# A change to a kernel

A Trainium2 kernel in raw Bass. Each change is traced through the code before it is run; then its result is given, and at the end why.

## The inputs

The reference program's inputs, by name, type and shape:

~~~text
x: float32 [1, 256, 512]
ctx_1024: float32 [1, 25088, 512]
L0_xattn_Wq: float32 [128, 512]
L0_xattn_bq: float32 [128]
L0_xattn_Wk: float32 [128, 512]
L0_xattn_bk: float32 [128]
L0_xattn_Wv: float32 [512, 512]
L0_xattn_bv: float32 [512]
L0_attn_W_kv_down: float32 [512, 128]
L0_attn_W_k_up: float32 [128, 512]
L0_attn_W_v_up: float32 [128, 512]
L0_attn_W_q: float32 [512, 512]
L0_attn_W_q_rope: float32 [512, 32]
L0_attn_W_k_rope: float32 [128, 32]
L0_attn_W_o: float32 [512, 512]
L0_ffn_gate_w: float32 [8, 512]
L0_ffn_wg: float32 [8, 512, 128]
L0_ffn_wu: float32 [8, 512, 128]
L0_ffn_wd: float32 [8, 128, 512]
~~~

## The kernel

This version passes the check below. Parts that the changes do not touch are left out, as marked.

~~~python
from contextlib import ExitStack
import concourse.bass as bass
from concourse import mybir
ALU = mybir.AluOpType
ACT = mybir.ActivationFunctionType
F32 = mybir.dt.float32
F32R = mybir.dt.float32r
BF16 = mybir.dt.bfloat16
U32 = mybir.dt.uint32
AX_X = mybir.AxisListType.X
P = 128
T = 256
D = 512
TILE = 2048
EPS = 1e-5
class Queues:
    def __init__(self, nc, ctx):
        self.nc, self.ctx = nc, ctx
        self.lists = {e: [] for e in ("sync", "scalar", "vector", "gpsimd", "tensor")}
        self.sems, self.count, self.seen = {}, {}, {}
    def put(self, eng, fn, waits=(), sig=None, inc=1):
        for m in waits:
            sem, value = m
            if self.seen.get((eng, sem), 0) < value:
                self.seen[(eng, sem)] = value
                self.lists[eng].append(("wait", self.sems[sem], value))
        if sig is None:
            self.lists[eng].append(("do", fn, None, 0))
            return None
        if sig not in self.sems:
            self.sems[sig] = self.ctx.enter_context(self.nc.semaphore("s_" + sig))
            self.count[sig] = 0
        self.count[sig] += inc
        self.lists[eng].append(("do", fn, self.sems[sig], inc))
        return sig, self.count[sig]
    def dma(self, eng, dst, src, sig, waits=()):
        return self.put(eng, lambda e: e.dma_start(dst, src), waits, sig, 16)
    def play(self, eng, e):
        for item in self.lists[eng]:
            if item[0] == "wait":
                e.wait_ge(item[1], item[2])
            else:
                ins = item[1](e)
                if item[2] is not None:
                    ins.then_inc(item[2], item[3])
def program(nc, x, ctxn, ctxt, wkt, wqt, wvt, bqk, bv, kvd, kup, vup, wq, qrope, krope, wo, gate, wg, wu, wd,
            cossin, ident, mask, sel, iota, out):
    NB = ctxn.shape[0] // D
    SC = 1.0 / float(P) ** 0.5
    with ExitStack() as ctx:
        q = Queues(nc, ctx)
        put, dma = q.put, q.dma
        def sb(name, shape, dt=F32):
            return ctx.enter_context(nc.sbuf_tensor(name, shape, dt))
        ps = [ctx.enter_context(nc.psum_tensor(f"ps{i}", [P, 1024], F32)) for i in range(4)]
        def bank(i):
            return ps[i // 2][:, 512 * (i % 2):512 * (i % 2) + 512]
        bqk_s = sb("bqk_s", [P, 2])
        id_s = sb("id_s", [P, P])
        x_s = sb("x_s", [P, 2, D])
        h_s = sb("h_s", [P, 2, D])
        hT = sb("hT", [P, 4, T])
        st = sb("st", [P, 64])
        sq = sb("sq", [1, 8])
        zacc = sb("zacc", [P, 1024])
        zcol = sb("zcol", [P, 2])
        zsum = sb("zsum", [P, T])
        wz = sb("wz", [P, 512], BF16)
        one_s = sb("one_s", [P, 1])
        wv_s = sb("wv_s", [P, 4, D])
        bv_s = sb("bv_s", [P, D])
        kvd_s = sb("kvd_s", [P, 4, P])
        kup_s = sb("kup_s", [P, D])
        vup_s = sb("vup_s", [P, D])
        wq_s = sb("wq_s", [P, 4, D])
        qr_s = sb("qr_s", [P, 4, P])
        kr_s = sb("kr_s", [P, P])
        wo_s = sb("wo_s", [P, 4, D])
        gate_s = sb("gate_s", [P, 4, P])
        cs_s = sb("cs_s", [64, T])
        mk_s = sb("mk_s", [P, 2, P], BF16)
        sel_s = sb("sel_s", [P, 1024], BF16)
        io_s = sb("io_s", [P, 8])
        raw = ExitStack()
        wd_s = raw.enter_context(nc.sbuf_tensor("wd_s", [P, 8, D], F32))
        stream = ExitStack()
        def sm(name, shape, dt=F32):
            return stream.enter_context(nc.sbuf_tensor(name, shape, dt))
# ... lines 89 to 104 left out
        stream.close()
        wg_s = raw.enter_context(nc.sbuf_tensor("wg_s", [P, 4, 8, P], F32))
        wu_s = raw.enter_context(nc.sbuf_tensor("wu_s", [P, 4, 8, P], F32))
        raw.close()
        wdl = sb("wdl", [P, 8, D], F32R)
        wgl = sb("wgl", [P, 4, 8, P], F32R)
        wul = sb("wul", [P, 4, 8, P], F32R)
        wgh = sb("wgh", [P, 4, 8, P], F32R)
        wuh = sb("wuh", [P, 4, 8, P], F32R)
        sm_s = sb("sm_s", [P, 12, 16])
        aT = sb("aT", [P, 4, T])
        lg = sb("lg", [P, 2, 8])
        mx = sb("mx", [P, 2, 8])
        ix = sb("ix", [P, 2, 8], U32)
        ixf = sb("ixf", [P, 2])
        oh = sb("oh", [P, 2, 8])
        ohT = sb("ohT", [P, T], BF16)
        att = ExitStack()
        def sa(name, shape, dt=F32):
            return att.enter_context(nc.sbuf_tensor(name, shape, dt))
        qa = sa("qa", [P, 16, T])
        vz = sa("vz", [P, 2, 16, P])
        ka = sa("ka", [P, 8, T])
        ckv = sa("ckv", [P, T])
        rt = sa("rt", [32, 6, T])
        w_s = [sa(f"w{i}", [P, 512]) for i in range(3)]
        wT = [sa(f"wT{i}", [P, 512]) for i in range(3)]
        att.close()
        wdh = sb("wdh", [P, 8, D], F32R)
        hTh = sb("hTh", [P, 4, T], F32R)
        hTl = sb("hTl", [P, 4, T], F32R)
        rg = [sb(f"rg{i}", [P, T]) for i in range(2)]
        g2 = [sb(f"g2{i}", [P, T]) for i in range(2)]
        g3 = [sb(f"g3{i}", [P, T]) for i in range(2)]
        it = [sb(f"it{i}", [P, T]) for i in range(2)]
        ith = [sb(f"ith{i}", [P, T], F32R) for i in range(3)]
# ... lines 141 to 143 left out
        DX = [dma("sync", x_s[:, r, :], xr[:, r, :], f"dx{r}") for r in range(2)]
        DWK = dma("scalar", wk_s[:], wkt, "dwk")
        DID = dma("scalar", id_s[:], ident, "did")
        wq0 = zf
        DBK = dma("scalar", bqk_s[:], bqk, "dbk")
        DWQ = dma("scalar", wq0[:, 0:512], wqt, "dwq")
        ctn = ctxn.rearrange("(b p j) d -> b p (j d)", p=P, j=4)
        n_rd, t_rd, n_ld, t_ld = {}, {}, {}, {}
        def load_t(b):
            t_ld[b] = dma("sync", rawt[b % 2][:], ctxt[b], f"dt{b % 2}", t_rd.get(b - 2, ()))
        def load_n(b):
            n_ld[b] = dma("sync", rawn[b % 2][:], ctn[b], f"dn{b % 2}", n_rd.get(b - 2, ()))
        HALF = (slice(0, TILE // 2), slice(TILE // 2, TILE))
        T0 = [dma("sync", rawt[0][:, n], ctxt[0][:, n], f"dt0{'ab'[k]}") for k, n in enumerate(HALF)]
        load_t(1)
        load_n(0)
        load_n(1)
        def layernorm(src, rows, psb, psfree=(), parts=None):
            marks = []
            WARM.append(put("scalar", lambda e: e.activation(sq[0:1, 1:2], sq[0:1, 0:1], ACT.Sqrt), [SQ0, *WARM], "lnw"))
            f = []
            def col(r, k, n=1):
                return st[:, 32 * r + k:32 * r + k + n]
            at = {}
            steps = [
                lambda r: put("vector", lambda e: e.bn_stats(col(r, 0, 6), src[:, r, :]), rows(r), "ln"),
                lambda r: put("vector", lambda e: e.bn_aggr(col(r, 8, 2), col(r, 0, 6)), [at[r]], "ln"),
                lambda r: put("vector", lambda e: e.tensor_scalar(col(r, 12), col(r, 9), EPS, None, ALU.add), [at[r]], "ln"),
                lambda r: put("scalar", lambda e: e.activation(col(r, 14), col(r, 12), ACT.Sqrt), [at[r]], "lnq"),
                lambda r: put("vector", lambda e: e.reciprocal(col(r, 16), col(r, 14)), [at[r]], "ln"),
                lambda r: put("vector", lambda e: e.scalar_tensor_tensor(
                    out=col(r, 18), in0=col(r, 12), scalar=col(r, 16), in1=col(r, 14), op0=ALU.mult, op1=ALU.add),
                    [at[r]], "ln"),
                lambda r: put("vector", lambda e: e.tensor_scalar(col(r, 20), col(r, 18), 0.5, None, ALU.mult), [at[r]], "ln"),
                lambda r: put("vector", lambda e: e.reciprocal(col(r, 22), col(r, 20)), [at[r]], "ln"),
                lambda r: put("vector", lambda e: e.tensor_scalar(h_s[:, r, :], src[:, r, :], col(r, 8), col(r, 22),
                                                                  ALU.subtract, ALU.mult), [at[r]], "lnh"),
            ]
            turns = [(k, r) for r in range(2) for k in range(len(steps))]
            for k, r in turns:
                at[r] = steps[k](r)
            for r in range(2):
                for k in range(4):
                    w = [at[r], DID] + (list(psfree) if k == 0 else [])
                    m = put("tensor", lambda e, r=r, k=k: e.transpose(bank(psb + r)[:, k * P:(k + 1) * P],
                                                                      h_s[:, r, k * P:(k + 1) * P], id_s[:]),
                            w, "lnt" if k == 3 else None)
                f.append(m)
            for r in range(2):
                t = bank(psb + r).rearrange("p (c n) -> p c n", c=4)
                n = slice(r * P, r * P + P)
                if parts:
                    hi = put("scalar", lambda e, t=t, n=n: e.activation(parts[0][:, :, n], t, ACT.Copy), [f[r]], "lne_h")
                    marks.append(put("vector", lambda e, t=t, n=n: e.tensor_tensor(
                        parts[1][:, :, n], t, parts[0][:, :, n], ALU.subtract), [hi], "lne_l"))
                    marks.append(put("scalar", lambda e, t=t, n=n: e.activation(hT[:, :, n], t, ACT.Copy),
                                     [marks[-1]], "lne_a"))
                elif r == 0:
                    marks.append(put("scalar", lambda e, t=t, n=n: e.activation(hT[:, :, n], t, ACT.Copy), [f[r]], "lne_a"))
                else:
                    marks.append(put("vector", lambda e, t=t, n=n: e.tensor_copy(hT[:, :, n], t), [f[r]], "lne_v"))
            return marks
        Th, Tl, Nh, Nl, KP, KPH, KPL, S, ZF, ZH, ZL, AV, ZA = ({} for _ in range(13))
        def split_t(b):
            before = [KP[k] for k in (b - 2,) if k in KP]
            Th[b] = put("scalar", lambda e: e.activation(th[b % 2][:], rawt[b % 2][:], ACT.Copy),
                        [t_ld[b]] + before, "th")
            Tl[b] = put("vector", lambda e: e.tensor_tensor(tl[b % 2][:], rawt[b % 2][:], th[b % 2][:], ALU.subtract),
                        [t_ld[b], Th[b]] + before, "tl")
            t_rd[b] = [Th[b], Tl[b]]
            if b + 2 < NB:
                load_t(b + 2)
        def half_h(b, k, ld):
            Th[b, k] = Th[b] = put("scalar", lambda e: e.activation(th[b][:, HALF[k]], rawt[b][:, HALF[k]], ACT.Copy),
                                   [ld], "th")
        def half_l(b, k, ld):
            Tl[b, k] = Tl[b] = put("vector", lambda e: e.tensor_tensor(
                tl[b][:, HALF[k]], rawt[b][:, HALF[k]], th[b][:, HALF[k]], ALU.subtract), [ld, Th[b, k]], "tl")
            t_rd[b] = [Th[b], Tl[b]]
            if k == 1:
                load_t(b + 2)
        WZ = put("gpsimd", lambda e: e.memset(wz[:], 0.0), (), "wz")
# ... lines 226 to 228 left out
        ONE = put("gpsimd", lambda e: e.memset(one_s[:], 1.0), (), "pz")
        SQ0 = put("vector", lambda e: e.memset(sq[:], 1.0), (), "sq0")
        WARM = [put("scalar", lambda e: e.activation(sq[0:1, 1:2], sq[0:1, 0:1], ACT.Sqrt), [SQ0], "lnw")]
        WKH = put("scalar", lambda e: e.activation(wkh[:], wk_s[:], ACT.Copy), [DWK], "wkh")
        def stat(k, n=2):
            return st[:, k:k + n]
# ... lines 235 to 254 left out
        WK = put("vector", lambda e: e.tensor_tensor(wkl[:], wk_s[:], wkh[:], ALU.subtract), [WKH], "wkl")
# ... lines 256 to 263 left out
        def split_n(b):
            Nh[b] = put("scalar", lambda e: e.activation(nh[b % 2][:], rawn[b % 2][:], ACT.Copy),
                        [n_ld[b]] + [AV[k] for k in (b - 2,) if k in AV], "nh")
            Nl[b] = put("vector", lambda e: e.tensor_tensor(nl[b % 2][:], rawn[b % 2][:], nh[b % 2][:], ALU.subtract),
                        [n_ld[b], Nh[b]] + [AV[k] for k in (b - 2,) if k in AV], "nl")
            n_rd[b] = [Nh[b], Nl[b]]
            if b + 2 < NB:
                load_n(b + 2)
        def keys(b, steps=range(3)):
            passes = [(wkh, th[b % 2]), (wkl, th[b % 2]), (wkh, tl[b % 2])]
            for i in steps:
                w, t = passes[i]
                for c in range(4):
                    tH, tL = Th.get((b, c // 2), Th[b]), Tl.get((b, c // 2), Tl[b])
                    wait = [WKH, tH] + [KPL[k] for k in (b - 2,) if k in KPL] if i == 0 else \
                        [WK] if i == 1 else [tL]
                    KP[b] = put("tensor", lambda e, w=w, t=t, c=c, i=i: e.matmul(
                        bank(b % 2), w[:, c * P:(c + 1) * P], t[:, c * 512:(c + 1) * 512],
                        start=(i == 0 and c == 0), stop=(i == 2 and c == 3)), wait, "kp" if (i, c) == (2, 3) else None)
        def key_parts(b):
            KPH[b] = put("scalar", lambda e: e.activation(kph[b % 2][:], bank(b % 2), ACT.Identity, bias=bqk_s[:, 1:2]),
                         [KP[b], DBK] + [S[k] for k in (b - 2,) if k in S], "kph")
            KPL[b] = put("vector", lambda e: e.scalar_tensor_tensor(
                out=kpl[b % 2][:], in0=bank(b % 2), scalar=bqk_s[:, 1:2], in1=kph[b % 2][:],
                op0=ALU.add, op1=ALU.subtract), [KPH[b]], "kpl")
        def scores(b):
            for j in range(4):
                o = bank(2 + j // 2)[:, T * (j % 2):T * (j % 2) + T]
                js = slice(j * P, (j + 1) * P)
                wait = [KPH[b], KPL[b], QP] + [ZF[k] for k in (b - 1,) if k in ZF]
                for i, (k, w) in enumerate([(kph, qph), (kph, qpl), (kpl, qph)]):
                    m = put("tensor", lambda e, o=o, js=js, k=k, w=w, i=i: e.matmul(
                        o, k[b % 2][:, js], w[:], start=(i == 0), stop=(i == 2)), wait,
                        "s" if (i == 2 and j % 2) else None)
                if j % 2:
                    S[b, j // 2] = m
            S[b] = m
        def weights(b):
            for g in range(2):
                gs = slice(512 * g, 512 * g + 512)
                m = put("scalar", lambda e, g=g, gs=gs: e.activation(zf[:, gs], bank(2 + g), ACT.Sigmoid, scale=SC),
                        [S[b, g]] + ([ZL[b - 1], ZA[b - 1]] if b else [QP_PE]), "zf")
            ZF[b] = m
            av = [AV[b - 2]] if b >= 2 else []
            ZH[b] = put("scalar", lambda e: e.activation(zh[b % 2][:], zf[:], ACT.Copy), [ZF[b]] + av, "zh")
            ZL[b] = put("vector", lambda e: e.tensor_tensor(zl[b % 2][:], zf[:], zh[b % 2][:], ALU.subtract), [ZH[b]] + av, "zl")
        def weight_sum(b):
            ZA[b] = put("vector", lambda e: e.tensor_tensor(zacc[:], zacc[:], zf[:], ALU.add),
                        [ZF[b], Z0] + ([ZA[b - 1]] if b else []), "za")
        def values(b, js=range(4)):
            n_h, n_l = nh[b % 2], nl[b % 2]
            passes = [(zh[b % 2], n_h), (zl[b % 2], n_h), (zh[b % 2], n_l)]
            for j in js:
                turns = [(r, i) for i in ((0, 2, 1) if b else (0, 1, 2)) for r in range(2)] if j == 0 else \
                    [(r, i) for r in range(2) for i in range(3)]
                for r, i in turns:
                    z, n = passes[i]
                    nH, nL = Nh.get((b, j // 2), Nh[b]), Nl.get((b, j // 2), Nl[b])
                    wait = {0: [ZH[b], nH], 1: [ZL[b]], 2: [nL]}[i]
                    AV[b] = put("tensor", lambda e, z=z, n=n, i=i, j=j, r=r: e.matmul(
                        bank(4 + r), z[:, j * T + r * P:j * T + r * P + P], n[:, j * D:(j + 1) * D],
                        start=(b == 0 and i == 0 and j == 0), stop=(b == NB - 1 and i == 2 and j == 3)),
                        wait, "av" if (j, r, i) == (3, 1, 2) else None)
        keys(0)
        for c in range(4):
            m = put("tensor", lambda e, c=c: e.matmul(bank(6)[:, 0:T], wq0[:, c * P:(c + 1) * P], hT[:, c, :],
                                                      start=(c == 0), stop=(c == 3)), hm + [DWQ], "qp" if c == 3 else None)
        QP_PE = m
        half_h(1, 0, t_ld[1])
        key_parts(0)
        QPH = put("scalar", lambda e: e.activation(qph[:], bank(6)[:, 0:T], ACT.Identity, bias=bqk_s[:, 0:1]),
                  [QP_PE, DBK], "qph")
        QP = put("vector", lambda e: e.scalar_tensor_tensor(
# ... lines 337 to 341 left out
        def first_n(k):
            n = HALF[k]
            Nh[0, k] = Nh[0] = put("scalar", lambda e: e.activation(nh[0][:, n], rawn[0][:, n], ACT.Copy), [n_ld[0]], "nh")
            Nl[0, k] = Nl[0] = put("vector", lambda e: e.tensor_tensor(
                nl[0][:, n], rawn[0][:, n], nh[0][:, n], ALU.subtract), [n_ld[0], Nh[0, k]], "nl")
            n_rd[0] = [Nh[0], Nl[0]]
            if k == 1:
                load_n(2)
        late = [(wv_s[:], wvt), (kvd_s[:], kvd), (wq_s[:], wq), (qr_s[:], qrope), (kr_s[:], krope), (kup_s[:], kup),
                (vup_s[:], vup), (wo_s[:], wo), (gate_s[:], gate), (wd_s[:, 0:4, :], wd[:, 0:4, :]),
                (wd_s[:, 4:8, :], wd[:, 4:8, :]), (cs_s[:], cossin), (mk_s[:], mask), (sel_s[:], sel),
                (io_s[:], iota), (bv_s[:], bv)]
        def parts_of(raw_w, hi, lo, marks, tag, eng="vector"):
            r_, h_, l_ = (w[:].rearrange("p a b c -> p (a b c)") if len(w.shape) == 4 else
                          w[:].rearrange("p a b -> p (a b)") for w in (raw_w, hi, lo))
            for k in range(4):
                n = slice(1024 * k, 1024 * k + 1024)
                m = put("scalar", lambda e, n=n: e.activation(h_[:, n], r_[:, n], ACT.Copy), marks, tag + "h")
                yield put(eng, lambda e, n=n: e.tensor_tensor(l_[:, n], r_[:, n], h_[:, n], ALU.subtract), [m],
                          tag + "l")
        for b in range(NB):
            if b == NB - 1:
                DWU = dma("sync", wu_s[:], wu, "dwu", t_rd[NB - 1] + t_rd[NB - 2])
                DWG = dma("sync", wg_s[:], wg, "dwg", n_rd[NB - 1] + n_rd[NB - 2])
            if b >= 2 and late:
                n = 1 if b < NB - 4 else len(late)
                for dst, src in late[:n]:
                    LATE = dma("sync", dst, src, "dlate")
                late = late[n:]
            if b < NB - 1:
                scores(b)
                weights(b)
# ... lines 374 to 379 left out
                split_n(b + 1)
                if b + 2 < NB:
                    split_t(b + 2)
            if b < NB - 2:
                values(b)
            if b == NB - 2:
                values(b, (0, 1))
                scores(b + 1)
                weights(b + 1)
                weight_sum(b + 1)
                values(b, (2, 3))
        ZS = put("vector", lambda e: e.tensor_reduce(zsum[:], zacc[:].rearrange("p (j n) -> p n j", j=4), AX_X, ALU.add),
                 [ZA[NB - 1]], "zs")
        wu_parts = parts_of(wu_s, wuh, wul, [DWU, KP[NB - 1]], "wu")
        next(wu_parts)
        next(wu_parts)
        values(NB - 1, (0, 1, 2))
        for r in range(2):
            m = put("tensor", lambda e, r=r: e.matmul(bank(0)[:, r:r + 1], zsum[:, r * P:r * P + P], one_s[:],
                                                      start=True, stop=True), [ZS, ONE, KPL[NB - 1]], "zs1" if r else None)
        values(NB - 1, (3,))
        ZR = put("vector", lambda e: e.tensor_copy(zcol[:], bank(0)[:, 0:2]), [m], "zr")
        LAST = AV[NB - 1]
        y_s = h_s
        yT = hT
        x1 = x_s
        ya = put("scalar", lambda e: e.activation(y_s[:, 0, :], bank(4), ACT.Copy), [LAST], "ya")
        yb = put("vector", lambda e: e.tensor_copy(y_s[:, 1, :], bank(5)), [LAST], "yb")
        XB = []
        for r in range(2):
            XB.append(put("vector", lambda e, r=r: e.scalar_tensor_tensor(
                out=x_s[:, r, :], in0=bv_s[:], scalar=zcol[:, r:r + 1], in1=x_s[:, r, :], op0=ALU.mult, op1=ALU.add),
                [ZR, LATE], "xb"))
        X1, XM = [], []
        YT = []
        for r in range(2):
            for k in range(4):
                f = put("tensor", lambda e, r=r, k=k: e.transpose(bank(6 + r)[:, k * P:(k + 1) * P],
                                                                  y_s[:, r, k * P:(k + 1) * P], id_s[:]),
                        [(ya, yb)[r]], "yt" if k == 3 else None)
            src = bank(6 + r).rearrange("p (c n) -> p c n", c=4)
            if r == 0:
                YT.append(put("scalar", lambda e, s=src: e.activation(yT[:, :, 0:P], s, ACT.Copy), [f], "yta"))
            else:
                YT.append(put("vector", lambda e, s=src: e.tensor_copy(yT[:, :, P:T], s), [f], "ytv"))
        for WUP in wu_parts:
            pass
        QZ = put("gpsimd", lambda e: e.memset(qa[:], 0.0), [LAST, KPL[NB - 1], Nl[NB - 1], ZL[NB - 1]], "pz2")
        OZ = put("gpsimd", lambda e: e.memset(ohT[:], 0.0), [ZA[NB - 1], QP], "pz2")
        VZ = put("gpsimd", lambda e: e.memset(vz[:], 0.0), [], "pz2")
        for r in range(2):
            for c in range(4):
                m = put("tensor", lambda e, r=r, c=c: e.matmul(
                    bank(2 + r), yT[:, c, r * P:(r + 1) * P], wv_s[:, c, :], start=(c == 0), stop=(c == 3)),
                    [YT[r], LATE, ZF[NB - 1]], "xp" if c == 3 else None)
            XM.append(m)
        def rows1(r):
            X1.append([put("vector", lambda e: e.tensor_tensor(x1[:, r, :], bank(2 + r), x_s[:, r, :], ALU.add),
                           [XM[r], XB[r]], "x1")])
            return X1[r]
        hm = layernorm(x1, rows1, 6, psfree=YT)
        for WGP in parts_of(wg_s, wgh, wgl, [DWG], "wg"):
            pass
        def project(psum, weights_of, what, sig, wait):
            for c in range(4):
                m = put("tensor", lambda e, c=c: e.matmul(psum, weights_of(c), what[:, c, :], start=(c == 0),
                                                          stop=(c == 3)), wait, sig if c == 3 else None)
            return m
        CK = project(bank(0)[:, 0:T], lambda c: kvd_s[:, c, :], hT, "ck", hm + [ZR, LATE])
        QR = project(bank(1)[:, 0:T], lambda c: qr_s[:, c, :], hT, "qr", [])
        CKV = put("scalar", lambda e: e.activation(ckv[:], bank(0)[:, 0:T], ACT.Copy), [CK], "ckv")
        KR = put("tensor", lambda e: e.matmul(bank(0)[:, 0:T], kr_s[:], ckv[:], start=True, stop=True), [CKV], "kr")
        KT, QT, VT = [], [], []
        for t in range(4):
            m = put("tensor", lambda e, t=t: e.matmul(ps[2][:, T * t:T * t + T], kup_s[:, P * t:P * t + P], ckv[:],
                                                      start=True, stop=True), [CKV, ya, yb], "k" if t % 2 else None)
            KT += [m] if t % 2 else []
        for t in range(4):
            m = project(ps[1][:, T * t:T * t + T], lambda c, t=t: wq_s[:, c, P * t:P * t + P], hT, "q", [X1[0][0], X1[1][0]])
            QT += [m] if t % 2 else []
        for r in range(2):
            VT.append(put("tensor", lambda e, r=r: e.matmul(bank(6 + r), ckv[:, r * P:r * P + P], vup_s[:],
                                                            start=True, stop=True), [CKV] + hm, "v"))
        def copies(n, psum, dst_of, marks, eng, sig):
            done = []
            for i in range(4):
                src = psum[32 * i:32 * i + 32, 512 * n:512 * n + 512].rearrange("p (t n) -> p t n", t=2)
                if eng[i] == "scalar":
                    done.append(put("scalar", lambda e, s=src, d=dst_of(i): e.activation(d, s, ACT.Copy), marks, sig + "a"))
                else:
                    done.append(put("vector", lambda e, s=src, d=dst_of(i): e.tensor_copy(d, s), marks, sig + "v"))
            return done
        def rotate(b, mark, base, dsts):
            put("vector", lambda e: e.tensor_tensor(rt[:, base, :], bank(b)[0:32, 0:T], cs_s[0:32, :],
                                                    ALU.mult), [mark], "rt")
            m = put("vector", lambda e: e.tensor_tensor(rt[:, base + 1, :], bank(b)[32:64, 0:T],
                                                        cs_s[32:64, :], ALU.mult), [], "rt")
            m = put("vector", lambda e: e.tensor_tensor(rt[:, base + 2, :], rt[:, base, :],
                                                        rt[:, base + 1, :], ALU.add), [m], "rt")
            src = rt[:, base + 2:base + 3, :].to_broadcast([32, 8, T])
            for d in dsts:
                k = put("vector", lambda e, d=d: e.tensor_copy(d, src), [m, QZ], "ro")
            return k
        QA, KA = [], []
        rotate(1, QR, 0, [qa[64 * u + 32:64 * u + 64, u::2, :] for u in range(2)])
        ROT = rotate(0, KR, 3, [ka[64 * u + 32:64 * u + 64, :, :] for u in range(2)])
        for n in range(2):
            KA.append(copies(n, ps[2], lambda i: ka[64 * (i % 2):64 * (i % 2) + 32, 4 * n + i // 2:4 * n + 4:2, :],
                             [KT[n]], ["scalar"] * 4, "ka"))
        for n in range(2):
            QA.append(copies(n, ps[1], lambda i: qa[64 * (i % 2):64 * (i % 2) + 32, 8 * n + i:8 * n + 8:4, :],
                             [QT[n], QZ], ["scalar", "vector", "scalar", "vector"], "qa"))
        for r in range(2):
            src = bank(6 + r).rearrange("p (t i d) -> p t i d", t=4, i=4)
            for i in range(4):
                VE = put("vector", lambda e, r=r, i=i, s=src: e.tensor_copy(
                    vz[:, r, i::4, 32 * i:32 * i + 32], s[:, :, i, :]), [VT[r], VZ], "ve")
        units = []
        for t in range(4):
            units += [(1, [4 * t, 4 * t + 1]), (1, [4 * t + 2, 4 * t + 3]), (0, [4 * t + i for i in range(4)])]
        NU = len(units)
        SS, NM, EX, SCD, TR, WT, PV, AE = ({} for _ in range(8))
        def u_scores(u):
            qt, heads = units[u]
            n = P * (qt + 1)
            for k, h in enumerate(heads):
                o = bank(u % 3)[:, n * k:n * k + n]
                wait = QA[h // 8] + KA[h // 8] + [ROT] + ([EX[u - 3]] if u >= 3 else [])
                put("tensor", lambda e, o=o, h=h, qt=qt, n=n: e.matmul(
                    o, qa[:, h, qt * P:qt * P + P], ka[:, h // 2, 0:n], start=True, stop=False), wait)
                SS[u] = put("tensor", lambda e, o=o, n=n: e.matmul(o[:, n - P:n], mk_s[:, 1, :], mk_s[:, 0, :],
                                                                   start=False, stop=True), [],
                            "ss" if h == heads[-1] else None)
        def u_soft(u):
            qt, heads = units[u]
            n, g = P * (qt + 1), len(heads)
            v = bank(u % 3).rearrange("p (g n) -> p g n", g=g)
            m = put("vector", lambda e: e.tensor_reduce(sm_s[:, u, 0:g], v, AX_X, ALU.max), [SS[u]], "mx")
            NM[u] = put("vector", lambda e: e.tensor_scalar(sm_s[:, u, 4:4 + g], sm_s[:, u, 0:g], -0.125, None,
                                                            ALU.mult), [m], "mx")
            for k in range(g):
                EX[u] = put("scalar", lambda e, k=k: e.activation(
                    w_s[u % 3][:, n * k:n * k + n], bank(u % 3)[:, n * k:n * k + n], ACT.Exp,
                    bias=sm_s[:, u, 4 + k:5 + k], scale=0.125, accum_out=sm_s[:, u, 8 + k:9 + k]),
                    [NM[u]] + ([TR[u - 3]] if u >= 3 else []), "ex")
        def u_scale(u):
            qt, heads = units[u]
            n, g = P * (qt + 1), len(heads)
            m = put("vector", lambda e: e.reciprocal(sm_s[:, u, 12:12 + g], sm_s[:, u, 8:8 + g]), [EX[u]], "rc")
            for k in range(g):
                SCD[u] = put("vector", lambda e, k=k: e.tensor_scalar(
                    w_s[u % 3][:, n * k:n * k + n], w_s[u % 3][:, n * k:n * k + n], sm_s[:, u, 12 + k:13 + k], None,
                    ALU.mult), [m], "sc")
        def u_trans(u):
            for k in range(4):
                TR[u] = put("tensor", lambda e, k=k: e.transpose(bank(3 + u % 3)[:, k * P:k * P + P],
                                                                 w_s[u % 3][:, k * P:k * P + P], id_s[:]),
                            [SCD[u], *QA[1], *KA[1]] + ([WT[u - 3]] if u >= 3 else []), "tr" if k == 3 else None)
        def u_evac(u):
            wait = [TR[u]] + ([PV[u - 3]] if u >= 3 else [])
            if u % 2:
                WT[u] = put("scalar", lambda e: e.activation(wT[u % 3][:], bank(3 + u % 3), ACT.Copy), wait, "wta")
            else:
                WT[u] = put("vector", lambda e: e.tensor_copy(wT[u % 3][:], bank(3 + u % 3)), wait, "wtv")
        def u_pv(u):
            qt, heads = units[u]
            t = heads[0] // 4
            o = bank(6 + t % 2)[:, qt * P:qt * P + P]
            jobs = [(h, kt) for h in heads for kt in range(qt + 1)]
            for n, (h, kt) in enumerate(jobs):
                first = n == 0 and u % 3 in (0, 2)
                last = n == len(jobs) - 1 and u % 3 in (1, 2)
                PV[u] = put("tensor", lambda e, n=n, h=h, kt=kt, f=first, l=last: e.matmul(
                    o, vz[:, kt, h, :], wT[u % 3][:, n * P:n * P + P], start=f, stop=l),
                    [WT[u], VE] + ([AE[t - 2]] if t >= 2 else []), "pv" if n == len(jobs) - 1 else None)
            if u % 3 == 2:
                AE[t] = put("scalar", lambda e, t=t: e.activation(aT[:, t, :], bank(6 + t % 2)[:, 0:T], ACT.Copy),
                            [PV[u]], "ae")
        for u in range(NU + 3):
            if u < NU:
                u_scores(u)
                u_soft(u)
            if 1 <= u <= NU:
                u_scale(u - 1)
            if 2 <= u < NU + 2:
                u_trans(u - 2)
                u_evac(u - 2)
            if u >= 3:
                u_pv(u - 3)
        wd_parts = parts_of(wd_s, wdh, wdl, [SS[NU - 1], LATE], "wd")
        next(wd_parts)
        next(wd_parts)
        X2, XM2 = [], []
        for r in range(2):
            for t in range(4):
                m = put("tensor", lambda e, r=r, t=t: e.matmul(bank(r), aT[:, t, r * P:r * P + P], wo_s[:, t, :],
                                                               start=(t == 0), stop=(t == 3)),
                        [AE[3], EX[NU - 1], EX[NU - 2], EX[NU - 3]], "wo" if t == 3 else None)
            XM2.append(m)
        def rows2(r):
            X2.append([put("vector", lambda e: e.tensor_tensor(x1[:, r, :], bank(r), x1[:, r, :], ALU.add),
                           [XM2[r]], "x2")])
            return X2[r]
        HP = layernorm(x1, rows2, 6, psfree=[AE[2], AE[3]], parts=(hTh, hTl))
        for WDP in wd_parts:
            pass
        GU, RG, IT, ITH, ITL, WD = ({} for _ in range(6))
        def experts_up(e_):
            for k, (wh, wl) in enumerate(((wgh, wgl), (wuh, wul))):
                n = 0
                for c in range(4):
                    for w, h in ((wh, hTh), (wh, hTl), (wl, hTh)):
                        n += 1
                        GU[e_] = put("tensor", lambda e, w=w, h=h, c=c, n=n, k=k: e.matmul(
                            bank(4 + e_ % 2)[:, k * T:k * T + T], w[:, c, e_, :], h[:, c, :], start=(n == 1),
                            stop=(n == 12)), [HP[0], HP[2], WGP, WUP] + ([IT[e_ - 2]] if e_ >= 2 else []),
                            "gu" if (k, n) == (1, 12) else None)
        def mid(e_):
# ... lines 598 to 601 left out
            a = put("vector", lambda e: e.scalar_tensor_tensor(out=g2[k][:], in0=b[:, 0:T], scalar=0.0, in1=rg[k][:],
                                                               op0=ALU.max, op1=ALU.mult), [RG[e_]], "g2")
            a = put("vector", lambda e: e.tensor_tensor(g3[k][:], b[:, T:2 * T], g2[k][:], ALU.mult), [a], "g2")
            IT[e_] = put("vector", lambda e: e.tensor_tensor(it[k][:], ps[e_ // 4][:, T * (e_ % 4):T * (e_ % 4) + T],
                                                             g3[k][:], ALU.mult),
                         [a, SEL] + ([ITH[e_ - 2]] if e_ >= 2 else []), "it")
            old = [WD[e_ - 3]] if e_ >= 3 else []
            ITH[e_] = put("scalar", lambda e: e.activation(ith[e_ % 3][:], it[k][:], ACT.Copy), [IT[e_]] + old, "ith")
            ITL[e_] = put("vector", lambda e: e.tensor_tensor(itl[e_ % 3][:], it[k][:], ith[e_ % 3][:], ALU.subtract),
                          [ITH[e_]] + old, "itl")
        def down(e_):
            for r in range(2):
                n = slice(r * P, r * P + P)
                for j, (i_, w) in enumerate(((ith, wdh), (ith, wdl), (itl, wdh))):
                    WD[e_] = put("tensor", lambda e, r=r, n=n, i_=i_, w=w, j=j: e.matmul(
                        bank(6 + r), i_[e_ % 3][:, n], w[:, e_, :], start=(e_ == 0 and j == 0),
                        stop=(e_ == 7 and j == 2)), [ITH[e_], ITL[e_], WDP] + HP, f"wd{r}" if j == 2 else None)
                if e_ == 7 and r == 0:
                    WD["first"] = WD[7]
        experts_up(0)
        for r in range(2):
            for c in range(4):
                LG = put("tensor", lambda e, r=r, c=c: e.matmul(bank(2)[:, P * r:P * r + P], hT[:, c, r * P:r * P + P],
                                                                gate_s[:, c, :], start=(c == 0), stop=(c == 3)),
                         HP, "lg" if (r, c) == (1, 3) else None)
        m = put("vector", lambda e: e.tensor_copy(lg[:], bank(2)[:, 0:2 * P].rearrange("p (r e) -> p r e", r=2)[:, :, 0:8]),
                [LG], "gt")
        for r in range(2):
            a = put("vector", lambda e, r=r: e.max(mx[:, r, :], lg[:, r, :]), [m], "gt")
            a = put("vector", lambda e, r=r: e.max_index(ix[:, r, :], mx[:, r, :], lg[:, r, :]), [a], "gt")
            a = put("vector", lambda e, r=r: e.tensor_copy(ixf[:, r:r + 1], ix[:, r, 0:1]), [a], "gt")
            OH = put("vector", lambda e, r=r: e.tensor_scalar(oh[:, r, :], io_s[:], ixf[:, r:r + 1], None,
# ... lines 634 to 639 left out
        for e_ in range(8):
            SEL = put("tensor", lambda e, e_=e_: e.matmul(ps[e_ // 4][:, T * (e_ % 4):T * (e_ % 4) + T],
# ... lines 642 to 650 left out
        OUT = []
        outr = out.rearrange("a (r p) d -> p (a r) d", p=P)
        for r in range(2):
            m = put("vector", lambda e, r=r: e.tensor_tensor(o_s[:, r, :], bank(6 + r), x1[:, r, :], ALU.add),
                    [WD["first"] if r == 0 else WD[7]], "o")
            OUT = dma("sync", outr[:, r, :], o_s[:, r, :], "dout", [m])
# ... lines 657 to 659 left out
        def _(e):
            q.play("sync", e)
        @block.scalar
        def _(e):
            q.play("scalar", e)
        @block.vector
        def _(e):
            q.play("vector", e)
        @block.gpsimd
        def _(e):
            q.play("gpsimd", e)
        @block.tensor
        def _(e):
            q.play("tensor", e)
def kernel(**inputs):
# ... lines 675 to 680 left out
    def chunked(w):
        return c(w.reshape(4, P, -1).transpose(1, 0, 2))
# ... lines 683 to 685 left out
    def swapped(w):
        s = np.concatenate([w[:, 16:], w[:, :16]], 1)
        return np.concatenate([w, s, w, s], 1)
# ... lines 689 to 695 left out
    arrays = {
# ... lines 697 to 719 left out
        "iota": c(np.tile(np.arange(8, dtype=np.float32), (P, 1))),
# ... lines 721 to 723 left out
    for name, a in arrays.items():
        feed[f"in_{name}"] = a
        args.append(nc.dram_tensor(f"in_{name}", a.shape, mybir.dt.from_np(a.dtype), kind="ExternalInput").ap())
    args.append(nc.dram_tensor("out_0", (1, T, D), F32, kind="ExternalOutput").ap())
# ... lines 728 to 731 left out
~~~

## The check

Each version is built for the chip and then run in the instruction-level simulator with its race detector on. The run must end, and the outputs must be finite and agree with the reference within bounds. A version can fail by a data race, a semaphore race, a deadlock, NaN or inf, wrong values, a read of memory that it has not written, or a refusal by the build. The simulator fills memory that was never written with NaN and refuses most reads of bytes that still belong to an earlier tile.

## Change 1, to the kernel above

~~~diff
--- before.py
+++ after.py
@@ -66,7 +66,7 @@
         zcol = sb("zcol", [P, 2])
         zsum = sb("zsum", [P, T])
         wz = sb("wz", [P, 512], BF16)
-        one_s = sb("one_s", [P, 1])
+        one_s = sb("one_s", [P, 32])
         wv_s = sb("wv_s", [P, 4, D])
         bv_s = sb("bv_s", [P, D])
         kvd_s = sb("kvd_s", [P, 4, P])
@@ -111,7 +111,7 @@
         wul = sb("wul", [P, 4, 8, P], F32R)
         wgh = sb("wgh", [P, 4, 8, P], F32R)
         wuh = sb("wuh", [P, 4, 8, P], F32R)
-        sm_s = sb("sm_s", [P, 12, 16])
+        sm_s = sb("sm_s", [P, 12, 8])
         aT = sb("aT", [P, 4, T])
         lg = sb("lg", [P, 2, 8])
         mx = sb("mx", [P, 2, 8])
@@ -122,13 +122,14 @@
         att = ExitStack()
         def sa(name, shape, dt=F32):
             return att.enter_context(nc.sbuf_tensor(name, shape, dt))
-        qa = sa("qa", [P, 16, T])
-        vz = sa("vz", [P, 2, 16, P])
+        qa = sa("qa", [P, 8, T])
+        v_s = sa("v_s", [P, 2, D])
+        rs = sa("rs", [P, D])
         ka = sa("ka", [P, 8, T])
         ckv = sa("ckv", [P, T])
         rt = sa("rt", [32, 6, T])
-        w_s = [sa(f"w{i}", [P, 512]) for i in range(3)]
-        wT = [sa(f"wT{i}", [P, 512]) for i in range(3)]
+        w_s = [sa(f"w{i}", [P, 512]) for i in range(4)]
+        wT = [sa(f"wT{i}", [P, 512]) for i in range(4)]
         att.close()
         wdh = sb("wdh", [P, 8, D], F32R)
         hTh = sb("hTh", [P, 4, T], F32R)
@@ -395,7 +396,7 @@
         next(wu_parts)
         values(NB - 1, (0, 1, 2))
         for r in range(2):
-            m = put("tensor", lambda e, r=r: e.matmul(bank(0)[:, r:r + 1], zsum[:, r * P:r * P + P], one_s[:],
+            m = put("tensor", lambda e, r=r: e.matmul(bank(0)[:, r:r + 1], zsum[:, r * P:r * P + P], one_s[:, 0:1],
                                                       start=True, stop=True), [ZS, ONE, KPL[NB - 1]], "zs1" if r else None)
         values(NB - 1, (3,))
         ZR = put("vector", lambda e: e.tensor_copy(zcol[:], bank(0)[:, 0:2]), [m], "zr")
@@ -424,9 +425,7 @@
                 YT.append(put("vector", lambda e, s=src: e.tensor_copy(yT[:, :, P:T], s), [f], "ytv"))
         for WUP in wu_parts:
             pass
-        QZ = put("gpsimd", lambda e: e.memset(qa[:], 0.0), [LAST, KPL[NB - 1], Nl[NB - 1], ZL[NB - 1]], "pz2")
-        OZ = put("gpsimd", lambda e: e.memset(ohT[:], 0.0), [ZA[NB - 1], QP], "pz2")
-        VZ = put("gpsimd", lambda e: e.memset(vz[:], 0.0), [], "pz2")
+        OZ = put("gpsimd", lambda e: e.memset(ohT[:], 0.0), [LAST, ZL[NB - 1], ZA[NB - 1]], "pz2")
         for r in range(2):
             for c in range(4):
                 m = put("tensor", lambda e, r=r, c=c: e.matmul(
@@ -478,95 +477,108 @@
                                                         rt[:, base + 1, :], ALU.add), [m], "rt")
             src = rt[:, base + 2:base + 3, :].to_broadcast([32, 8, T])
             for d in dsts:
-                k = put("vector", lambda e, d=d: e.tensor_copy(d, src), [m, QZ], "ro")
+                k = put("vector", lambda e, d=d: e.tensor_copy(d, src), [m], "ro")
             return k
         QA, KA = [], []
-        rotate(1, QR, 0, [qa[64 * u + 32:64 * u + 64, u::2, :] for u in range(2)])
+        rotate(1, QR, 0, [qa[64 * u + 32:64 * u + 64, :, :] for u in range(2)])
         ROT = rotate(0, KR, 3, [ka[64 * u + 32:64 * u + 64, :, :] for u in range(2)])
+        def slots(w, n, i):
+            return w[64 * (i % 2):64 * (i % 2) + 32, 4 * n + i // 2:4 * n + 4:2, :]
         for n in range(2):
-            KA.append(copies(n, ps[2], lambda i: ka[64 * (i % 2):64 * (i % 2) + 32, 4 * n + i // 2:4 * n + 4:2, :],
-                             [KT[n]], ["scalar"] * 4, "ka"))
+            KA.append(copies(n, ps[2], lambda i: slots(ka, n, i), [KT[n]], ["scalar"] * 4, "ka"))
         for n in range(2):
-            QA.append(copies(n, ps[1], lambda i: qa[64 * (i % 2):64 * (i % 2) + 32, 8 * n + i:8 * n + 8:4, :],
-                             [QT[n], QZ], ["scalar", "vector", "scalar", "vector"], "qa"))
-        for r in range(2):
-            src = bank(6 + r).rearrange("p (t i d) -> p t i d", t=4, i=4)
-            for i in range(4):
-                VE = put("vector", lambda e, r=r, i=i, s=src: e.tensor_copy(
-                    vz[:, r, i::4, 32 * i:32 * i + 32], s[:, :, i, :]), [VT[r], VZ], "ve")
-        units = []
-        for t in range(4):
-            units += [(1, [4 * t, 4 * t + 1]), (1, [4 * t + 2, 4 * t + 3]), (0, [4 * t + i for i in range(4)])]
-        NU = len(units)
-        SS, NM, EX, SCD, TR, WT, PV, AE = ({} for _ in range(8))
-        def u_scores(u):
-            qt, heads = units[u]
+            QA.append(copies(n, ps[1], lambda i: slots(qa, n, i), [QT[n]], ["scalar", "vector", "scalar", "vector"], "qa"))
+        put("scalar", lambda e: e.activation(sq[0:1, 3:4], sq[0:1, 0:1], ACT.Exp), [SQ0], "exw")
+        for r in range(2):
+            VE = put("vector", lambda e, r=r: e.tensor_copy(v_s[:, r, :], bank(6 + r)), [VT[r]], "ve")
+        pairs = []
+        for g in range(2):
+            pairs += [(g, 1, [8 * g + k for k in range(4)]), (g, 1, [8 * g + 4 + k for k in range(4)]),
+                      (g, 0, [8 * g + k for k in range(8)])]
+        NU = len(pairs)
+        SS, NM, EX, TR, WT, PV, AE = ({} for _ in range(7))
+        def sbank(p, u):
+            return bank(2 * (p % 2) + u)
+        def a_scores(p):
+            g, qt, heads = pairs[p]
             n = P * (qt + 1)
-            for k, h in enumerate(heads):
-                o = bank(u % 3)[:, n * k:n * k + n]
-                wait = QA[h // 8] + KA[h // 8] + [ROT] + ([EX[u - 3]] if u >= 3 else [])
-                put("tensor", lambda e, o=o, h=h, qt=qt, n=n: e.matmul(
-                    o, qa[:, h, qt * P:qt * P + P], ka[:, h // 2, 0:n], start=True, stop=False), wait)
-                SS[u] = put("tensor", lambda e, o=o, n=n: e.matmul(o[:, n - P:n], mk_s[:, 1, :], mk_s[:, 0, :],
-                                                                   start=False, stop=True), [],
-                            "ss" if h == heads[-1] else None)
-        def u_soft(u):
-            qt, heads = units[u]
-            n, g = P * (qt + 1), len(heads)
-            v = bank(u % 3).rearrange("p (g n) -> p g n", g=g)
-            m = put("vector", lambda e: e.tensor_reduce(sm_s[:, u, 0:g], v, AX_X, ALU.max), [SS[u]], "mx")
-            NM[u] = put("vector", lambda e: e.tensor_scalar(sm_s[:, u, 4:4 + g], sm_s[:, u, 0:g], -0.125, None,
-                                                            ALU.mult), [m], "mx")
-            for k in range(g):
-                EX[u] = put("scalar", lambda e, k=k: e.activation(
-                    w_s[u % 3][:, n * k:n * k + n], bank(u % 3)[:, n * k:n * k + n], ACT.Exp,
-                    bias=sm_s[:, u, 4 + k:5 + k], scale=0.125, accum_out=sm_s[:, u, 8 + k:9 + k]),
-                    [NM[u]] + ([TR[u - 3]] if u >= 3 else []), "ex")
-        def u_scale(u):
-            qt, heads = units[u]
-            n, g = P * (qt + 1), len(heads)
-            m = put("vector", lambda e: e.reciprocal(sm_s[:, u, 12:12 + g], sm_s[:, u, 8:8 + g]), [EX[u]], "rc")
-            for k in range(g):
-                SCD[u] = put("vector", lambda e, k=k: e.tensor_scalar(
-                    w_s[u % 3][:, n * k:n * k + n], w_s[u % 3][:, n * k:n * k + n], sm_s[:, u, 12 + k:13 + k], None,
-                    ALU.mult), [m], "sc")
-        def u_trans(u):
-            for k in range(4):
-                TR[u] = put("tensor", lambda e, k=k: e.transpose(bank(3 + u % 3)[:, k * P:k * P + P],
-                                                                 w_s[u % 3][:, k * P:k * P + P], id_s[:]),
-                            [SCD[u], *QA[1], *KA[1]] + ([WT[u - 3]] if u >= 3 else []), "tr" if k == 3 else None)
-        def u_evac(u):
-            wait = [TR[u]] + ([PV[u - 3]] if u >= 3 else [])
-            if u % 2:
-                WT[u] = put("scalar", lambda e: e.activation(wT[u % 3][:], bank(3 + u % 3), ACT.Copy), wait, "wta")
+            for i, h in enumerate(heads):
+                u, k = h % 2, i // 2
+                rows = slice(64 * u, 64 * u + 64)
+                put("tensor", lambda e, h=h, u=u, k=k, rows=rows, i=i: e.matmul(
+                    sbank(p, u)[:, n * k:n * k + n], qa[rows, h // 2, qt * P:qt * P + P], ka[rows, h // 2, 0:n],
+                    start=(i < 2), stop=False),
+                    [*QA[g], *KA[g], ROT] + ([EX[p - 2, u]] if p >= 2 else []))
+            c = 512 // n
+            for u in range(2):
+                o = sbank(p, u).rearrange("p (c n) -> p c n", c=c)[:, :, n - P:n]
+                SS[p, u] = put("tensor", lambda e, o=o: e.matmul(
+                    o, mk_s[:, 1, :], mk_s[:, 0:1, :].to_broadcast([P, c, P]), start=False, stop=True), [], "ss")
+        def a_max(p, u):
+            g, qt, heads = pairs[p]
+            c = 4 // (qt + 1)
+            k = 2 * p + u
+            v = sbank(p, u).rearrange("p (c n) -> p c n", c=c)
+            m = put("vector", lambda e: e.tensor_reduce(sm_s[:, k, 0:c], v, AX_X, ALU.max), [SS[p, u]], "mx")
+            NM[p, u] = put("vector", lambda e: e.tensor_scalar(sm_s[:, k, 4:4 + c], sm_s[:, k, 0:c], -0.125, None,
+                                                               ALU.mult), [m], "mx")
+        def a_exp(p, u):
+            g, qt, heads = pairs[p]
+            n, k, w = P * (qt + 1), 2 * p + u, w_s[2 * (p % 2) + u]
+            for c in range(512 // n):
+                EX[p, u] = put("scalar", lambda e, c=c: e.activation(
+                    w[:, n * c:n * c + n], sbank(p, u)[:, n * c:n * c + n], ACT.Exp,
+                    bias=sm_s[:, k, 4 + c:5 + c], scale=0.125), [NM[p, u]] + ([TR[p - 2, u]] if p >= 2 else []), "ex")
+        def a_trans(p, u):
+            for c in range(4):
+                TR[p, u] = put("tensor", lambda e, c=c: e.transpose(
+                    bank(4 + u)[:, c * P:c * P + P], w_s[2 * (p % 2) + u][:, c * P:c * P + P], id_s[:]),
+                    [EX[p, u], *KA[1]] + ([WT[p - 1, u]] if p else []), "tr" if c == 3 else None)
+        def a_evac(p, u):
+            wait = [TR[p, u]] + ([PV[p - 2]] if p >= 2 else [])
+            dst = wT[2 * (p % 2) + u]
+            if u == 0:
+                WT[p, u] = put("scalar", lambda e: e.activation(dst[:], bank(4 + u), ACT.Copy), wait, "wta")
             else:
-                WT[u] = put("vector", lambda e: e.tensor_copy(wT[u % 3][:], bank(3 + u % 3)), wait, "wtv")
-        def u_pv(u):
-            qt, heads = units[u]
-            t = heads[0] // 4
-            o = bank(6 + t % 2)[:, qt * P:qt * P + P]
-            jobs = [(h, kt) for h in heads for kt in range(qt + 1)]
-            for n, (h, kt) in enumerate(jobs):
-                first = n == 0 and u % 3 in (0, 2)
-                last = n == len(jobs) - 1 and u % 3 in (1, 2)
-                PV[u] = put("tensor", lambda e, n=n, h=h, kt=kt, f=first, l=last: e.matmul(
-                    o, vz[:, kt, h, :], wT[u % 3][:, n * P:n * P + P], start=f, stop=l),
-                    [WT[u], VE] + ([AE[t - 2]] if t >= 2 else []), "pv" if n == len(jobs) - 1 else None)
-            if u % 3 == 2:
-                AE[t] = put("scalar", lambda e, t=t: e.activation(aT[:, t, :], bank(6 + t % 2)[:, 0:T], ACT.Copy),
-                            [PV[u]], "ae")
-        for u in range(NU + 3):
-            if u < NU:
-                u_scores(u)
-                u_soft(u)
-            if 1 <= u <= NU:
-                u_scale(u - 1)
-            if 2 <= u < NU + 2:
-                u_trans(u - 2)
-                u_evac(u - 2)
-            if u >= 3:
-                u_pv(u - 3)
-        wd_parts = parts_of(wd_s, wdh, wdl, [SS[NU - 1], LATE], "wd")
+                WT[p, u] = put("vector", lambda e: e.tensor_copy(dst[:], bank(4 + u)), wait, "wtv")
+        def a_pv(p):
+            g, qt, heads = pairs[p]
+            for bk in (6, 7):
+                for kt in range(qt + 1):
+                    for i, h in enumerate(heads):
+                        u, t, d = h % 2, h // 4, 32 * (h % 4)
+                        c = (i // 2) * (qt + 1) + kt
+                        o = bank(bk)[d:d + 32, T * (t % 2) + qt * P:T * (t % 2) + qt * P + P]
+                        lhs = v_s[:, kt, 32 * h:32 * h + 32] if bk == 6 else one_s[:]
+                        last = (bk, kt, i) == (7, qt, len(heads) - 1)
+                        opens, closes = (p % 3, kt) == (0, 0), p % 3 == 2 and i >= 4
+                        m = put("tensor", lambda e, o=o, lhs=lhs, u=u, c=c, opens=opens, closes=closes: e.matmul(
+                            o, lhs, wT[2 * (p % 2) + u][:, c * P:c * P + P], start=opens, stop=closes),
+                            [WT[p, 0], WT[p, 1], VE, ONE] + ([AE[g - 1]] if g else []), "pv" if last else None)
+            PV[p] = m
+        def a_norm(g):
+            m = put("vector", lambda e: e.reciprocal(rs[:], bank(7)), [PV[3 * g + 2]], "rc")
+            AE[g] = put("vector", lambda e: e.tensor_tensor(
+                aT[:, 2 * g:2 * g + 2, :], bank(6).rearrange("p (t n) -> p t n", t=2),
+                rs[:].rearrange("p (t n) -> p t n", t=2), ALU.mult), [m], "ae")
+        for p in range(NU + 2):
+            if p < NU:
+                a_scores(p)
+                a_max(p, 0)
+                a_max(p, 1)
+            if 1 <= p <= NU:
+                a_trans(p - 1, 0)
+                a_trans(p - 1, 1)
+                a_evac(p - 1, 0)
+                a_evac(p - 1, 1)
+            if p < NU:
+                a_exp(p, 0)
+                a_exp(p, 1)
+            if p >= 2:
+                a_pv(p - 2)
+                if p % 3 == 1:
+                    a_norm((p - 2) // 3)
+        wd_parts = parts_of(wd_s, wdh, wdl, [SS[NU - 1, 1], LATE], "wd")
         next(wd_parts)
         next(wd_parts)
         X2, XM2 = [], []
@@ -574,13 +586,13 @@
             for t in range(4):
                 m = put("tensor", lambda e, r=r, t=t: e.matmul(bank(r), aT[:, t, r * P:r * P + P], wo_s[:, t, :],
                                                                start=(t == 0), stop=(t == 3)),
-                        [AE[3], EX[NU - 1], EX[NU - 2], EX[NU - 3]], "wo" if t == 3 else None)
+                        [AE[1], EX[NU - 2, 0], EX[NU - 2, 1]], "wo" if t == 3 else None)
             XM2.append(m)
         def rows2(r):
             X2.append([put("vector", lambda e: e.tensor_tensor(x1[:, r, :], bank(r), x1[:, r, :], ALU.add),
                            [XM2[r]], "x2")])
             return X2[r]
-        HP = layernorm(x1, rows2, 6, psfree=[AE[2], AE[3]], parts=(hTh, hTl))
+        HP = layernorm(x1, rows2, 6, psfree=[AE[1]], parts=(hTh, hTl))
         for WDP in wd_parts:
             pass
         GU, RG, IT, ITH, ITL, WD = ({} for _ in range(6))
~~~

### Trace

1. The diff, hunk by hunk.
 - `one_s` grows to `[P, 32]`.
 - `sm_s` shrinks to `[P, 12, 8]`.
 - `qa` is halved to 8 slots. `vz` is replaced by `v_s` and `rs`, and there are four `w_s` and four `wT`.
 - The `zs1` matmul takes `one_s[:, 0:1]`.
 - `QZ` and `VZ` go. `OZ` waits `[LAST, ZL, ZA]` and alone signals "pz2" in that block.
 - `rotate` loses `QZ`, and the `qa` destinations become `qa[64 * u + 32:64 * u + 64, :, :]`.
 - The `qa` copies use `slots`. An Exp warm-up signals "exw". `v_s` is copied from banks 6 and 7.
 - Attention is rewritten over six `pairs`: scores in banks 0 to 3, transposes in 4 and 5, products in 6, row sums in 7.
 - `wd_parts`, `wo` and the second `layernorm` get new marks.

2. Space. The `att` group was 16+16+8+1+6+6+6 = 59 KiB. It is now 8+4+2+8+1+6+8+8 = 45 KiB. The rest changes by about a hundred bytes, so the peak does not grow materially.

3. Is `qa` completely written without its memset? `slots(qa, n, i)` writes rows 0-31 or 64-95. For head h = 4(2n+tt)+i the slot is 4n+2tt+i//2 = h//2, and the rows start at 64(h%2). `rotate` writes rows 32-63 and 96-127 of all eight slots. Every byte that scores read has a writer, and the layout matches `ka`.

4. Do the new `qa` and `v_s` writes outrun the old stream data once `QZ` is gone? The first `rotate` waits `QR`. That follows `hm`, `X1`, `XM`, `YT`, `ya` or `yb`, and `LAST`. `LAST` follows matmuls that waited `Nl`, `ZL`, `ZH` and, through the scores, `KPL` and `QP`. `OZ` gets the same from `LAST`, plus `ZA` for the last vector read of `zf`. The exact stream layout is partly left out, but these waits cover the printed users.

5. Later reuse. `wdh` covers 16 KiB: `qa` at 0-8, `v_s` at 8-12, `rs` at 12-14, and the first 2 KiB of `ka`. The two early `next(wd_parts)` write bytes 0-8 KiB, only `qa`, behind `SS[5, 1]`. The later two stand behind the second layernorm, hence behind `XM2`, `AE[1]` and `PV[5]`. Reads of `v_s`, `rs` and `ka` have ended by then.

6. Statistics indices. `k = 2 * p + u` runs 0 to 11. For qt = 1, c = 2 uses columns 0-1 and 4-5; for qt = 0, c = 4 uses 0-3 and 4-7. Width 8 suffices.

7. Written bits in scores. `start=(i < 2)` opens each of the two banks once, on all 128 output partitions. Later `k` have start False and find clear bits, so they overwrite. The mask matmul adds to columns 128-255 and 384-511 for n = 256, or to all 512 for n = 128. The operands on rows 64-127 share partitions and start at 64, a permitted row tile. The two row halves go to different banks.

8. Written bits in `a_pv`. Pair 0 with kt = 0 opens the quadrants at d = 0, 32, 64 and 96, once each per bank. Pair 1 writes columns 384-511 with start False on clear bits. Pair 2 writes 0-127 and 256-383 the same way. The Trainium skill's PSUM page says clearing acts on bank × quadrant, so nothing partial is lost. `one_s[:]` gives 32 identical rows of exponential sums, and `a_norm` divides by them.

9. Order of the pipeline. Tensor issues scores(p), transposes(p-1), products(p-2). Scores(p) wait `EX[p - 2, u]`; the transposes need `EX[p-1]`, whose scores came earlier. Products(3) wait `AE[0]`, put after products(2) in turn p = 4. No cycle appears. Each of "ex", "ss", "pv", "ae", "wta" and "wtv" is incremented by one engine in the printed lines.

10. Who still reads each PSUM bank when attention takes it? Before attention:
 - bank 0 holds KR and bank 1 holds QR, both read by `rotate`, and `ROT` closes them;
 - `ps[2]`, banks 4 and 5, is read by `KA`, and `a_trans` waits `*KA[1]`, which closes both;
 - banks 6 and 7 are read into `v_s`, and `VE` closes them;
 - `ps[1]`, banks 2 and 3, is read by `QA`: `QA[0]` reads columns 0-511, bank 2, and `QA[1]` reads columns 512-1023, bank 3.

11. Which pair first writes banks 2 and 3? `sbank(p, u)` is `bank(2 * (p % 2) + u)`, so p = 1 writes bank 2 with u = 0 and bank 3 with u = 1. `pairs[1]` is `(0, 1, [4, 5, 6, 7])`, so g = 0. The wait is `[*QA[g], *KA[g], ROT]`: "qaa" ≥ 2, "qav" ≥ 2, the first four "kaa", and `ROT`. The `EX` term is absent for p < 2. `QA[1]` carries "qaa" 3 and 4 and "qav" 3 and 4.

12. Does anything earlier on the tensor queue imply `QA[1]`? Ahead of `a_scores(1)` stand the projections, `VT`, and `a_scores(0)`, which has the same g = 0 waits. `a_trans(0, 0)` comes after `a_scores(1)`, and it waits `EX[0, 0]` and `*KA[1]`. Those waits come too late to protect this write.

13. The consequence at p = 1, i = 1: head 5 writes `bank(3)[:, 0:256]` with start True. Scalar copies i = 0, 2 and vector copies i = 1, 3 of `QA[1]` may still read bank 3. The matmul destroys query projections for heads 8 to 15. The PSUM page also calls two engines on one bank × quadrant at once a collision. The matmuls of p = 0 in between give delay, not order.

14. Do later pairs repeat it? Pair 3 has g = 1 and waits `QA[1]`; pair 2 uses banks 0 and 1. Only pair 1 is exposed. For `wo`, banks 0 and 1 follow `EX[4, u]`; bank 6 and 7 reuse follows `AE[1]`. Both close.

15. Weighing. The space, layout, written bits and reuse of SBUF hold on the printed lines. The open place is pair 1's write of bank 3 against the `QA[1]` reads, which no semaphore orders on any path. The forecast is a data race in PSUM; wrong numbers would appear only if timing made the accesses meet.

Verdict before the run: it fails with a data race (chance of passing: 6 in 100).

### Result

The version failed with a data race.

~~~text
PsumBankConflict: PSUM bank conflict (core 0): DVE READ(ps1) and the earlier PE WRITE(ps1) both use PSUM bank 3, partitions 32-63, and nothing orders them: the earlier instruction is PE instruction #2443 and engine DVE is only synchronized with PE instructions through #2433.
Prior Instruction I-5288 :  PE Matmult out=[dt.float32@ps1_set+512:[[1024, 128], [1, 256]]] in=[dt.float32@ka_set+131584:[[2048, 64], [1, 256]], dt.float32@qa_set+131712:[[2048, 64], [1, 128]]] start_tensor_calc=True stop_tensor_calc=False tile_size=(64, 128) tile_position=(64, 0) 
Current Instruction I-2135 : DVE TensorCopy wait:S[s_q]>=4 out=[dt.float32@qa_set+132096:[[2048, 32], [512, 2], [1, 256]]] in=[dt.float32@ps1_set+33280:[[1024, 32], [1, 512]]]  update:S[s_qav]++1
~~~

## Trying a fix

Steps 11 to 13 found this fault. PE #2443 is head 5's first score matmul into bank 3; the DVE copy waiting `s_q` ≥ 4 is `QA[1]`, i = 1, on partitions 32-63. Pair 1 must wait `QA[1]`; pair 0 can keep `QA[0]`.

~~~diff
--- before.py
+++ after.py
@@ -509,5 +509,5 @@
                     sbank(p, u)[:, n * k:n * k + n], qa[rows, h // 2, qt * P:qt * P + P], ka[rows, h // 2, 0:n],
                     start=(i < 2), stop=False),
-                    [*QA[g], *KA[g], ROT] + ([EX[p - 2, u]] if p >= 2 else []))
+                    [*QA[min(p, 1)], *KA[g], ROT] + ([EX[p - 2, u]] if p >= 2 else []))
             c = 512 // n
             for u in range(2):
~~~

Pair 1 now waits "qaa" and "qav" ≥ 4, so all four copies out of bank 3 finish before it writes; those counts include `QA[0]`. The copies wait only `QT[1]`, issued earlier on the tensor queue, so no cycle arises. No space or signal count changes. What remains is a fault the first one hid, perhaps in the written bits of `a_pv` or in left-out lines. The printed banks and buffers close, so a pass is likely. Chance of passing: 87 in 100.

The patched version passed the check.

The pass confirms that pair 1 lacked a wait for `QA[1]` and that the added one adds no deadlock; it was not run on a chip. The patch cures the fault and keeps the whole change. It gives up only an overlap: pair 1's bank 2 scores, with u = 0, now also wait for the bank 3 copies, which only u = 1 needs. The printed code shows no other place to mend.

## Why change 1 failed

The rule is that the first new writer in a PSUM bank × quadrant must be ordered after every last reader there on another engine, by its own wait or by earlier waits that imply it, whichever data it consumes itself. The Trainium skill's PSUM page gives the reason: a TensorE write and a VectorE read on one bank × quadrant at once collide and give wrong data. A matmul that lands first overwrites unread projections. Before the change bank 3 was first reused by `u_trans(0)`, which waited `*QA[1]`.

The trace in hindsight. The forecast of the trace was right, and steps 11 to 13 decided it. The message confirms the vector side; the scalar copies with i = 0 and 2 are exposed by the same missing wait, though the message does not name them.

Step 2 is off in "The rest changes by about a hundred bytes": `one_s` gains 124 bytes and `sm_s` loses 384, a net loss of 260. Its conclusion stands.

Step 13 is too wide in "The matmul destroys query projections for heads 8 to 15". Head 5 writes columns 0 to 255 of bank 3, which hold heads 8 to 11; heads 12 to 15 lie in the columns that head 7 writes.

Step 15 is too narrow in "wrong numbers would appear only if timing made the accesses meet". A matmul that lands wholly before a copy reads also gives wrong numbers, because the copy then takes scores in place of projections.

Step 4 leans on the partly left-out stream layout and says so. The pass of the patched version shows no checker fault in `qa` coverage, written bits or reuse of `wdh`. No second fault was named.

To carry over. When attention or similar work is moved to other PSUM banks, list for each bank its last readers and the first new writer, and check that this writer is ordered after every one of them on another engine that reads a quadrant it writes, by a wait of its own or by one that an earlier instruction on its path made. A wait chosen by the data consumed, such as `QA[g]`, need not cover the readers of the bank overwritten.
